# Cross-attention with layernorm followed by a two-expert gated feed-forward layer

A Trainium2 kernel in raw Bass, and a series of changes to it. Each change is traced through the code, then its result is given.

The kernel walks 16 batches in steps of two: one step written out first, a hardware loop of three trips with two steps each, one last step and a tail. Each engine has its own queue, and semaphores order all data between queues. In phase c the tensor engine forms the scores, values and sums of batch c, the scores for the row maxima of batch c + 1 and part of the feed-forward of an earlier pair, while vector, Pool and scalar prepare batch c + 2 (layernorm and a split of q and k into three bf16 parts) and sync moves data. The eight PSUM banks are two for smax, two for st, one for od, two for ff and one for tr, which the transposes of xn and of the maxima share. Most semaphores count once per batch or per head, and `count` turns the loop index and c into an absolute threshold.

## The reference

~~~python
import numpy as np
import jax
import jax.numpy as jnp
def _softmax(x, axis=-1):
    return jax.nn.softmax(x, axis=axis)
def _gelu(x):
    return jax.nn.gelu(x, approximate=True)
def _silu(x):
    return jax.nn.silu(x)
def _sigmoid(x):
    return jax.nn.sigmoid(x)
def _layernorm(x, axis=-1, eps=1e-05):
    m = jnp.mean(x, axis=axis, keepdims=True)
    v = jnp.var(x, axis=axis, keepdims=True)
    return (x - m) / jnp.sqrt(v + eps)
def _scatter_add(tgt, idx, src, axis=0):
    return tgt.at[idx].add(src)
def _segment_sum(src, seg, n):
    return jax.ops.segment_sum(src, seg, n)
kernel_name = 'mk_xattn_ffn_d1_seqx_r8_6cfca1'
def setup_inputs(seed: int=0):
    np.random.seed(seed)
    _w = jnp.asarray
    def _rec_inputs():
        import jax
        import jax.numpy as jnp
        _rk = jax.random.key(seed)
        x = 7.22e-05 + 1 * jax.random.normal(jax.random.fold_in(_rk, 1), (16, 128, 256), jnp.float32)
        _lenS = 128 - jax.random.randint(jax.random.fold_in(_rk, 7), (16,), 0, max(1, 128 // 4) + 1, jnp.int32)
        _lenS2 = 128 - jax.random.randint(jax.random.fold_in(_rk, 8), (16,), 0, max(1, 128 // 4) + 1, jnp.int32)
        _ctx_2048P = jax.random.normal(jax.random.fold_in(_rk, 11), (16, 16, 256), jnp.float32)
        _ctx_2048c = jax.random.dirichlet(jax.random.fold_in(_rk, 511), 0.3 * jnp.ones((16,), jnp.float32), (16, 128))
        _ctx_2048t = jnp.einsum('bsk,bkd->bsd', _ctx_2048c, _ctx_2048P)
        _ctx_2048t = _ctx_2048t * jax.lax.rsqrt(jnp.mean(jnp.square(_ctx_2048t)) + 1e-12) * 0.953939
        ctx_2048 = 4.13588e-05 + 0.999923 * (_ctx_2048t + 0.3 * jax.random.normal(jax.random.fold_in(_rk, 611), (16, 128, 256), jnp.float32))
        return (x, ctx_2048)
    x, ctx_2048 = _rec_inputs()
    def _L0_xattn_setup():
        import jax, jax.numpy as jnp
        import numpy as np
        N_HEAD = 8
        key = jax.random.key(seed)
        k1, k2, k3 = jax.random.split(key, 3)
        B, D, L = (4, 128, 256)
        q = jax.random.normal(k1, (B, D, L), dtype=jnp.float32)
        k = jax.random.normal(k2, (B, D, L), dtype=jnp.float32)
        v = jax.random.normal(k3, (B, D, L), dtype=jnp.float32)
        gamma = jnp.ones((), dtype=jnp.float32)
        return {'q': q, 'k': k, 'v': v, 'gamma': gamma}
    _L0_xattn_all = _L0_xattn_setup()
    _L0_xattn_in = {k: v for k, v in _L0_xattn_all.items() if k in ('gamma',)}
    del _L0_xattn_all
    def _L0_ffn_setup():
        import jax, jax.numpy as jnp
        import numpy as np
        H = 256
        key = jax.random.key(seed)
        ks = jax.random.split(key, 10)
        s = 1.0 / np.sqrt(H)
        x = jax.random.normal(ks[0], (4, 256, H), dtype=jnp.float32)
        Wg = jax.random.uniform(ks[1], (2, H), jnp.float32, -s, s)
        W0a = jax.random.uniform(ks[2], (2 * H, H), jnp.float32, -s, s)
        b0a = jax.random.uniform(ks[3], (2 * H,), jnp.float32, -s, s)
        W0b = jax.random.uniform(ks[4], (H, 2 * H), jnp.float32, -s, s)
        b0b = jax.random.uniform(ks[5], (H,), jnp.float32, -s, s)
        W1a = jax.random.uniform(ks[6], (2 * H, H), jnp.float32, -s, s)
        b1a = jax.random.uniform(ks[7], (2 * H,), jnp.float32, -s, s)
        W1b = jax.random.uniform(ks[8], (H, 2 * H), jnp.float32, -s, s)
        b1b = jax.random.uniform(ks[9], (H,), jnp.float32, -s, s)
        return {'x': x, 'Wg': Wg, 'W0a': W0a, 'b0a': b0a, 'W0b': W0b, 'b0b': b0b, 'W1a': W1a, 'b1a': b1a, 'W1b': W1b, 'b1b': b1b}
    _L0_ffn_all = _L0_ffn_setup()
    _L0_ffn_in = {k: v for k, v in _L0_ffn_all.items() if k in ('Wg', 'W0a', 'b0a', 'W0b', 'b0b', 'W1a', 'b1a', 'W1b', 'b1b')}
    del _L0_ffn_all
    return {'x': x, 'ctx_2048': ctx_2048, 'L0_xattn_gamma': _L0_xattn_in['gamma'], 'L0_ffn_Wg': _L0_ffn_in['Wg'], 'L0_ffn_W0a': _L0_ffn_in['W0a'], 'L0_ffn_b0a': _L0_ffn_in['b0a'], 'L0_ffn_W0b': _L0_ffn_in['W0b'], 'L0_ffn_b0b': _L0_ffn_in['b0b'], 'L0_ffn_W1a': _L0_ffn_in['W1a'], 'L0_ffn_b1a': _L0_ffn_in['b1a'], 'L0_ffn_W1b': _L0_ffn_in['W1b'], 'L0_ffn_b1b': _L0_ffn_in['b1b']}
def reference(x, ctx_2048, L0_xattn_gamma, L0_ffn_Wg, L0_ffn_W0a, L0_ffn_b0a, L0_ffn_W0b, L0_ffn_b0b, L0_ffn_W1a, L0_ffn_b1a, L0_ffn_W1b, L0_ffn_b1b):
    import jax
    import jax.numpy as jnp
    def _L0_xattn_ref(q, k, v, gamma):
        import jax, jax.numpy as jnp
        import numpy as np
        N_HEAD = 8
        B, Dq, Lq = q.shape
        Dv, Lk = (v.shape[-2], v.shape[-1])
        h = N_HEAD
        dq = Dq // h
        dv = Dv // h
        qh = q.reshape(B, h, dq, Lq)
        kh = k.reshape(B, h, dq, Lk)
        vh = v.reshape(B, h, dv, Lk)
        scale = 1.0 / jnp.sqrt(jnp.asarray(dq, dtype=q.dtype))
        qk = jnp.einsum('bhdq,bhdl->bhql', qh, kh) * scale
        sm = jax.nn.softmax(qk, axis=-1)
        ret = jnp.einsum('bhql,bhdl->bhdq', sm, vh)
        ret = ret.reshape(B, Dv, Lq)
        return gamma * ret
    def _L0_ffn_ref(x, Wg, W0a, b0a, W0b, b0b, W1a, b1a, W1b, b1b):
        import jax, jax.numpy as jnp
        import numpy as np
        H = 256
        scores = jax.nn.softmax(jnp.einsum('bsh,eh->bse', x, Wg), axis=-1)
        top_expert = jnp.argmax(scores, axis=-1)
        h0 = jax.nn.gelu(jnp.einsum('bsh,fh->bsf', x, W0a) + b0a, approximate=False)
        out0 = jnp.einsum('bsf,hf->bsh', h0, W0b) + b0b
        h1 = jax.nn.relu(jnp.einsum('bsh,fh->bsf', x, W1a) + b1a)
        out1 = jnp.einsum('bsf,hf->bsh', h1, W1b) + b1b
        mask0 = (top_expert == 0).astype(x.dtype)[..., None]
        return out0 * mask0 + out1 * (1.0 - mask0)
    x = x + _L0_xattn_ref(_layernorm(x, axis=-1), ctx_2048, ctx_2048, L0_xattn_gamma)
    x = x + _L0_ffn_ref(_layernorm(x, axis=-1), L0_ffn_Wg, L0_ffn_W0a, L0_ffn_b0a, L0_ffn_W0b, L0_ffn_b0b, L0_ffn_W1a, L0_ffn_b1a, L0_ffn_W1b, L0_ffn_b1b)
    return x
_drawn_inputs = setup_inputs
def setup_inputs(seed=0):
    import zlib
    import numpy as np
    out = dict(_drawn_inputs(seed))
    spreads = {}
    factors = {'L0_ffn_b0a': 6.217, 'L0_ffn_b0b': 2.916, 'L0_ffn_b1a': 5.067, 'L0_ffn_b1b': 2.784}
    for name, (base, spread) in spreads.items():
        noise = np.random.default_rng([zlib.crc32(name.encode()), seed]).standard_normal(out[name].shape)
        drawn = base * np.exp(spread * noise) if base else spread * noise
        out[name] = jnp.asarray(drawn.astype(out[name].dtype))
    for name, factor in factors.items():
        out[name] = (out[name] * factor).astype(out[name].dtype)
    return out
~~~

## The kernel

This version passes the check below.

~~~python
from contextlib import ExitStack
import concourse.bass as bass
from concourse import mybir
F32 = mybir.dt.float32
BF16 = mybir.dt.bfloat16
ACT = mybir.ActivationFunctionType
ALU = mybir.AluOpType
AX = mybir.AxisListType
B, C, L = 16, 128, 256
HEADS = 8
DH = C // HEADS
LC = L // 128
EXPERTS = 2
HID = 2 * L
HM = HID // 128
UNITS = EXPERTS * HM
PAIR = 2
TOK = PAIR * C
SLOTS = 4
EPS = 1e-5
SCALE = float(DH) ** -0.5
Q_PARTS = (0, 0, 0, 1, 1, 2)
K_PARTS = (0, 1, 2, 0, 1, 0)
STACK = DH * len(Q_PARTS)
ROWS = STACK + 2
STACK_INC = 16 * len(Q_PARTS)
ORDER = (0, 2, 4, 6, 1, 3, 5, 7)
STEPS = B // PAIR
LOOPS = (STEPS - 2) // 2
LAST_C = 5
LD_INC = 4 * 16
def count(i, c, per=1, plus=0):
    return i * (SLOTS * per) + (c * per + plus)
def rounds(i, c, per):
    return i * per + (c // SLOTS + 1) * per
def build(nc, x, ctx, vt_pad, w1, w2, b1, b2, wg, gamma, out):
    with ExitStack() as stack:
        def sb(name, shape, dt=F32):
            return stack.enter_context(nc.sbuf_tensor(name, shape, dt))
        def pb(name, shape, dt=F32):
            return stack.enter_context(nc.psum_tensor(name, shape, dt))
        def sem(name):
            return stack.enter_context(nc.semaphore(name))
        xt = sb("xt", [128, SLOTS, L])
        qk = sb("qk", [128, SLOTS, 2, L])
        vt = sb("vt", [128, SLOTS, LC, HEADS, 32])
        w1t = sb("w1t", [128, LC, EXPERTS, HID])
        w2t = sb("w2t", [128, UNITS, L])
        b1t = sb("b1t", [128, UNITS])
        wgb = sb("wgb", [128, EXPERTS, L])
        gam = sb("gam", [128, 1])
        identf = sb("identf", [128, 128])
        identb = sb("identb", [128, 128], BF16)
        half = sb("half", [128, 2, 32])
        onesb = sb("onesb", [128, 128], BF16)
        power = sb("power", [128, 1])
        bias_f = sb("bias_f", [128, EXPERTS * L])
        bias_r = sb("bias_r", [128, EXPERTS * L])
        bias_p = sb("bias_p", [128, 3, EXPERTS * L], BF16)
        bias_rows = sb("bias_rows", [128, EXPERTS * L], BF16)
        mv1 = sb("mv1", [128, 2, 16])
        mv2 = sb("mv2", [128, 2, 16])
        rest = sb("rest", [128, 2, L])
        parts = sb("parts", [128, 2, 2, 3, L], BF16)
        qkst = sb("qkst", [128, SLOTS, HEADS, 2, L], BF16)
        nmax = sb("nmax", [128, 2, LC, HEADS])
        mparts = sb("mparts", [128, 2, LC, 2, HEADS], BF16)
        mrow = sb("mrow", [2 * HEADS, 2, L], BF16)
        P = sb("P", [128, 2, HEADS, LC, L])
        psum_l = sb("psum_l", [128, 2, HEADS, L])
        rden = sb("rden", [128, L])
        att = sb("att", [128, L])
        x1 = sb("x1", [128, SLOTS, L])
        xn = sb("xn", [128, 2, L])
        gate_prod = sb("gate_prod", [128, 2, L])
        logit = sb("logit", [128, SLOTS, EXPERTS])
        mask = sb("mask", [128, SLOTS, EXPERTS])
        xnT = sb("xnT", [128, 2, LC, TOK])
        hid = sb("hid", [128, 2, UNITS, TOK])
        yt = sb("yt", [128, 2, L])
        y = sb("y", [128, 2, L])
        smax = [pb(f"smax{n}", [128, LC, L]) for n in range(2)]
        st = [pb(f"st{n}", [128, LC, L]) for n in range(2)]
        od = pb("od", [128, 2, L])
        ff = [pb(f"ff{n}", [128, 2, TOK]) for n in range(2)]
        tr = pb("tr", [128, 512])
        tr_x = tr[:, 0:LC * 128].rearrange("p (a t) -> p a t", a=LC)
        tr_m = tr[0:2 * HEADS, 256:384].bitcast(BF16)
        s_ld = [sem(f"s_ld{n}") for n in range(SLOTS)]
        s_w = sem("s_w")
        s_small = sem("s_small")
        s_stk = [sem(f"s_stk{n}") for n in range(SLOTS)]
        s_mst = [sem(f"s_mst{n}") for n in range(SLOTS)]
        s_st = [sem(f"s_st{n}") for n in range(2)]
        s_const = sem("s_const")
        s_ones = sem("s_ones")
        s_bias = sem("s_bias")
        s_stat1, s_aggr1, s_var1, s_rstd1, s_qn = map(sem, ("s_stat1", "s_aggr1", "s_var1", "s_rstd1", "s_qn"))
        s_hi, s_rest, s_mid, s_rest2, s_lo = map(sem, ("s_hi", "s_rest", "s_mid", "s_rest2", "s_lo"))
        s_smax = sem("s_smax")
        s_max = sem("s_max")
        s_mhi, s_mmid = sem("s_mhi"), sem("s_mmid")
        s_mT = sem("s_mT")
        s_mrow = sem("s_mrow")
        s_sc = sem("s_sc")
        s_exp = sem("s_exp")
        s_add = sem("s_add")
        s_pv = sem("s_pv")
        s_rden, s_att, s_x1 = sem("s_rden"), sem("s_att"), sem("s_x1")
        s_stat2, s_aggr2, s_var2, s_rstd2, s_xn = map(sem, ("s_stat2", "s_aggr2", "s_var2", "s_rstd2", "s_xn"))
        s_logit = sem("s_logit")
        s_mask = sem("s_mask")
        s_xT, s_xTc = sem("s_xT"), sem("s_xTc")
        s_g1 = sem("s_g1")
        s_hid = sem("s_hid")
        s_g2 = sem("s_g2")
        s_y0, s_y = sem("s_y0"), sem("s_y")
        block = stack.enter_context(nc.Block())
        def steps(eng, step, tail):
            step(0, 0, first=True)
            with eng.Fori(0, LOOPS) as i:
                step(i, 2)
                step(i, 4)
            step(0, 2 * (STEPS - 1), last=True)
            tail()
        @block.sync
        def _(sp):
            def slot_free(i, c):
                if not (c < SLOTS and isinstance(i, int)):
                    sp.wait_ge(s_x1, count(i, c, 1, -3))
            def load(i, c):
                s = c % SLOTS
                b = count(i, c)
                sp.dma_start(xt[:, s, :], x[b]).then_inc(s_ld[s], 16)
                for n, src in enumerate((x, ctx)):
                    sp.dma_start(qk[:, s, n, :], src[b].rearrange("(h d) l -> d h l", d=DH)).then_inc(s_ld[s], 16)
                sp.dma_start(vt[:, s, :, :, :].rearrange("p a h d -> p (a h d)"), vt_pad[b]).then_inc(s_ld[s], 16)
            def stacks(i, c):
                s = c % SLOTS
                sp.wait_ge(s_lo, count(i, c, 1, 1))
                six = parts[:, c % 2, :, :, :].rearrange("p n a l -> p (n a) l")
                for r, (qp, kp) in enumerate(zip(Q_PARTS, K_PARTS)):
                    sp.dma_start(qkst[DH * r:DH * (r + 1), s, :, :, :],
                                 six[:, qp:kp + 4:kp + 3 - qp, :]).then_inc(s_stk[s], 16)
            def store(i, c):
                sp.wait_ge(s_y, count(i, c, 1, 1))
                sp.wait_ge(s_small, 64)
                sp.dma_start(out[count(i, c)], y[:, c % 2, :]).then_inc(s_st[c % 2], 16)
            def phase(i, c, last=False, ffn=True):
                n_left = B - c if last else SLOTS
                if c % 2 and ffn:
                    store(i, c - 3)
                if n_left > 3:
                    if c == LAST_C and not isinstance(i, int):
                        with sp.If(i < LOOPS - 1):
                            load(nc.s_assert_within(i, 0, LOOPS - 2), c + 3)
                    else:
                        slot_free(i, c + 3)
                        load(i, c + 3)
                if n_left > 2:
                    stacks(i, c + 2)
                if c % 2 and ffn:
                    store(i, c - 2)
            load(0, 0)
            sp.dma_start(bias_f[:, :], b2.partition_broadcast(128)).then_inc(s_small, 16)
            sp.dma_start(gam[:, :], gamma.partition_broadcast(128)).then_inc(s_small, 16)
            sp.dma_start(wgb[:, :, :].rearrange("p a c -> p (a c)"), wg.partition_broadcast(128)).then_inc(s_small, 16)
            sp.dma_start(b1t[:, :], b1).then_inc(s_small, 16)
            load(0, 1)
            load(0, 2)
            stacks(0, 0)
            stacks(0, 1)
            sp.dma_start(w1t[:, :, :, :].rearrange("p a e f -> p (a e f)"), w1).then_inc(s_w, 16)
            sp.dma_start(w2t[:, :, :].rearrange("p u l -> p (u l)"), w2).then_inc(s_w, 16)
            def step(i, c, first=False, last=False):
                phase(i, c, last, not first)
                phase(i, c + 1, last, not first)
            def tail():
                store(0, B - 2)
                store(0, B - 1)
                for n in range(2):
                    sp.wait_ge(s_st[n], 16 * (B // 2 + 1))
            steps(sp, step, tail)
        @block.gpsimd
        def _(pool):
            pool.memset(identf[:, :], 0.0).then_inc(s_const, 1)
            pool.memset(power[:, :], -0.5).then_inc(s_const, 1)
            pool.memset(half[:, :, :], 0.0).then_inc(s_const, 1)
            pool.wait_ge(s_const, 3)
            pool.affine_select(out=identf[:, :], in_=identf[:, :], compare_op=ALU.not_equal, fill=1.0,
                               base=0, pattern=[[-1, 128]], channel_multiplier=1).then_inc(s_const, 1)
            for e in range(2):
                pool.memset(half[:, e, 16 * e:16 * e + 16], 1.0).then_inc(s_const, 1)
            pool.wait_ge(s_const, 6)
            pool.tensor_copy(identb[:, :], identf[:, :]).then_inc(s_const, 1)
            def rstd(i, c, mv, s_var, s_rstd):
                pool.wait_ge(s_var, count(i, c, 1, 1))
                pool.tensor_tensor(mv[:, c % 2, 11:12], mv[:, c % 2, 10:11], power[:, :], ALU.pow).then_inc(s_rstd, 1)
            def rest1(i, c):
                if not (c < 1 and isinstance(i, int)):
                    pool.wait_ge(s_lo, count(i, c))
                pool.wait_ge(s_hi, count(i, c, 1, 1))
                pool.tensor_tensor(rest[:, :, :], qk[:, c % SLOTS, :, :], parts[:, c % 2, :, 0, :],
                                   ALU.subtract).then_inc(s_rest, 1)
            def rest2(i, c):
                pool.wait_ge(s_mid, count(i, c, 1, 1))
                pool.tensor_tensor(parts[:, c % 2, :, 2, :], rest[:, :, :], parts[:, c % 2, :, 1, :],
                                   ALU.subtract).then_inc(s_lo, 1)
            def add(i, c, k):
                h = ORDER[k]
                pool.wait_ge(s_exp, count(i, c, HEADS, k + 1))
                pool.tensor_tensor(psum_l[:, c % 2, h, :], P[:, c % 2, h, 0, :], P[:, c % 2, h, 1, :],
                                   ALU.add).then_inc(s_add, 1)
            for c in range(2):
                rstd(0, c, mv1, s_var1, s_rstd1)
                rest1(0, c)
                rest2(0, c)
            def phase(i, c, last=False):
                prep = not last or c + 2 < B
                if not (c < 2 and isinstance(i, int)):
                    pool.wait_ge(s_pv, count(i, c, 1, -1))
                for k in range(HEADS):
                    if k == 4 and prep:
                        rest1(i, c + 2)
                    if k == 2 and not (c < 1 and isinstance(i, int)):
                        rstd(i, c - 1, mv2, s_var2, s_rstd2)
                    if k == 2 and prep:
                        rstd(i, c + 2, mv1, s_var1, s_rstd1)
                    if k == 7 and prep:
                        rest2(i, c + 2)
                    add(i, c, k)
            def step(i, c, first=False, last=False):
                phase(i, c, last)
                phase(i, c + 1, last)
            steps(pool, step, lambda: rstd(0, B - 1, mv2, s_var2, s_rstd2))
        @block.vector
        def _(dve):
            for n in range(2):
                dve.sem_inc(s_st[n], 16)
            dve.memset(qkst[STACK:ROWS, :, :, 1, :], 1.0).then_inc(s_ones, 1)
            dve.memset(onesb[:, :], 1.0).then_inc(s_ones, 1)
            dve.memset(bias_rows[:, :], 0.0).then_inc(s_ones, 1)
            def stats(i, c, src, mv, s_stat, s_aggr, s_var):
                m = mv[:, c % 2, :]
                dve.bn_stats(m[:, 0:6], src).then_inc(s_stat, 1)
                dve.wait_ge(s_stat, count(i, c, 1, 1))
                dve.memset(m[:, 12:13], 0.0)
                dve.bn_aggr(m[:, 8:10], m[:, 0:6]).then_inc(s_aggr, 1)
                dve.wait_ge(s_aggr, count(i, c, 1, 1))
                dve.tensor_scalar_add(m[:, 10:11], m[:, 9:10], EPS).then_inc(s_var, 1)
            def stats1(i, c):
                s = c % SLOTS
                dve.wait_ge(s_ld[s], rounds(i, c, LD_INC))
                stats(i, c, qk[:, s, 0, :], mv1, s_stat1, s_aggr1, s_var1)
            def normalise(i, c, dst, src, mv, s_rstd, s_done):
                m = mv[:, c % 2, :]
                dve.wait_ge(s_rstd, count(i, c, 1, 1))
                dve.tensor_scalar(dst, src, m[:, 8:9], m[:, 11:12], ALU.subtract, ALU.mult).then_inc(s_done, 1)
            def q_norm(i, c):
                s = c % SLOTS
                normalise(i, c, qk[:, s, 0, :], qk[:, s, 0, :], mv1, s_rstd1, s_qn)
            def take_max(i, c, k):
                dve.wait_ge(s_smax, count(i, c, HEADS, k + 1))
                dve.tensor_reduce(nmax[:, c % 2, :, ORDER[k]], smax[k % 2][:, :, :], AX.X, ALU.max,
                                  negate=True).then_inc(s_max, 1)
            def split_max(i, c):
                dve.wait_ge(s_max, count(i, c + 1, HEADS))
                dve.tensor_copy(mparts[:, c % 2, :, 0, :], nmax[:, c % 2, :, :]).then_inc(s_mhi, 1)
                dve.wait_ge(s_mhi, count(i, c, 1, 1))
                dve.tensor_tensor(mparts[:, c % 2, :, 1, :], nmax[:, c % 2, :, :], mparts[:, c % 2, :, 0, :],
                                  ALU.subtract).then_inc(s_mmid, 1)
            def post_recip(i, c):
                dve.wait_ge(s_pv, count(i, c, 1, 1))
                dve.reciprocal(rden[:, :], od[:, 1, :]).then_inc(s_rden, 1)
            def post_scale(i, c):
                dve.wait_ge(s_rden, count(i, c, 1, 1))
                dve.scalar_tensor_tensor(out=att[:, :], in0=od[:, 0, :], scalar=gam[:, 0:1], in1=rden[:, :],
                                         op0=ALU.mult, op1=ALU.mult).then_inc(s_att, 1)
            def post_add(i, c):
                dve.wait_ge(s_att, count(i, c, 1, 1))
                dve.tensor_tensor(x1[:, c % SLOTS, :], att[:, :], xt[:, c % SLOTS, :], ALU.add).then_inc(s_x1, 1)
            def stats2(i, c):
                dve.wait_ge(s_x1, count(i, c, 1, 1))
                stats(i, c, x1[:, c % SLOTS, :], mv2, s_stat2, s_aggr2, s_var2)
            def x_norm(i, c):
                normalise(i, c, xn[:, c % 2, :], x1[:, c % SLOTS, :], mv2, s_rstd2, s_xn)
            def gate(i, c):
                s = c % SLOTS
                dve.wait_ge(s_xn, count(i, c, 1, 1))
                if not (c < 1 and isinstance(i, int)):
                    dve.wait_ge(s_logit, count(i, c, 2))
                for e in range(EXPERTS):
                    dve.tensor_tensor_reduce(out=gate_prod[:, e, :], in0=xn[:, c % 2, :], in1=wgb[:, e, :],
                                             scale=1.0, scalar=0.0, op0=ALU.mult, op1=ALU.add,
                                             accum_out=logit[:, s, e:e + 1]).then_inc(s_logit, 1)
                dve.wait_ge(s_logit, count(i, c, 2, 2))
                for e, op in enumerate((ALU.is_ge, ALU.is_lt)):
                    dve.tensor_tensor(mask[:, s, e:e + 1], logit[:, s, 0:1], logit[:, s, 1:2], op).then_inc(s_mask, 1)
            def final(i, c):
                s, t = c % SLOTS, c % 2
                dve.wait_ge(s_g2, count(i, c, 1, 1))
                dve.wait_ge(s_mask, count(i, c, 2, 2))
                dve.scalar_tensor_tensor(out=yt[:, t, :], in0=ff[t][:, 0, :], scalar=mask[:, s, 0:1],
                                         in1=x1[:, s, :], op0=ALU.mult, op1=ALU.add).then_inc(s_y0, 1)
                dve.wait_ge(s_y0, count(i, c, 1, 1))
                dve.wait_ge(s_st[t], i * (SLOTS // 2 * 16) + (c // 2 + 1) * 16)
                dve.scalar_tensor_tensor(out=y[:, t, :], in0=ff[t][:, 1, :], scalar=mask[:, s, 1:2],
                                         in1=yt[:, t, :], op0=ALU.mult, op1=ALU.add).then_inc(s_y, 1)
            for c in range(2):
                stats1(0, c)
            for c in range(2):
                q_norm(0, c)
            dve.wait_ge(s_small, 64)
            dve.tensor_copy(bias_p[:, 0, :], bias_f[:, :]).then_inc(s_bias, 1)
            dve.wait_ge(s_bias, 1)
            dve.tensor_tensor(bias_r[:, :], bias_f[:, :], bias_p[:, 0, :], ALU.subtract).then_inc(s_bias, 1)
            dve.wait_ge(s_bias, 2)
            dve.tensor_copy(bias_p[:, 1, :], bias_r[:, :]).then_inc(s_bias, 1)
            dve.wait_ge(s_bias, 3)
            dve.tensor_tensor(bias_p[:, 2, :], bias_r[:, :], bias_p[:, 1, :], ALU.subtract).then_inc(s_bias, 1)
            dve.wait_ge(s_bias, 4)
            dve.wait_ge(s_ones, 3)
            for n in range(3):
                dve.tensor_copy(bias_rows[32 * n:32 * n + 1, :], bias_p[32 * n:32 * n + 1, n, :]).then_inc(s_bias, 1)
            for k in range(HEADS):
                take_max(0, 0, k)
            split_max(0, 0)
            def phase(i, c, last=False, ffn=True):
                n_left = B - c if last else SLOTS
                before = not (c < 1 and isinstance(i, int))
                if before:
                    post_recip(i, c - 1)
                    post_scale(i, c - 1)
                    post_add(i, c - 1)
                    stats2(i, c - 1)
                if n_left > 2:
                    stats1(i, c + 2)
                for k in range(HEADS):
                    if n_left > 1:
                        take_max(i, c + 1, k)
                    if k == c % 2:
                        if before:
                            x_norm(i, c - 1)
                        if n_left > 2:
                            q_norm(i, c + 2)
                    if before and k == 3:
                        gate(i, c - 1)
                    if ffn and c % 2 and k == 5:
                        final(i, c - 3)
                if n_left > 1:
                    split_max(i, c + 1)
                if ffn and c % 2:
                    final(i, c - 2)
            def step(i, c, first=False, last=False):
                phase(i, c, last, not first)
                phase(i, c + 1, last, not first)
            def tail():
                c = B - 1
                post_recip(0, c)
                post_scale(0, c)
                post_add(0, c)
                stats2(0, c)
                x_norm(0, c)
                gate(0, c)
                final(0, B - 2)
                final(0, B - 1)
            steps(dve, step, tail)
        @block.scalar
        def _(act):
            def copy_hi(i, c):
                s = c % SLOTS
                act.wait_ge(s_ld[s], rounds(i, c, LD_INC))
                act.wait_ge(s_qn, count(i, c, 1, 1))
                if not (c < 2 and isinstance(i, int)):
                    act.wait_ge(s_stk[s ^ 2], rounds(i, c - 2, STACK_INC))
                act.activation(parts[:, c % 2, :, 0, :], qk[:, s, :, :], ACT.Copy).then_inc(s_hi, 1)
            def copy_mid(i, c):
                act.wait_ge(s_rest, count(i, c, 1, 1))
                act.activation(parts[:, c % 2, :, 1, :], rest[:, :, :], ACT.Copy).then_inc(s_mid, 1)
            def exp(i, c, k):
                act.wait_ge(s_sc, count(i, c, HEADS, k + 1))
                act.activation(P[:, c % 2, ORDER[k], :, :], st[k % 2][:, :, :], ACT.Exp,
                               scale=SCALE).then_inc(s_exp, 1)
            def copy_max_rows(i, c):
                if not (c < 2 and isinstance(i, int)):
                    act.wait_ge(s_mst[(c - 2) % SLOTS], rounds(i, c - 2, 16))
                act.wait_ge(s_mT, count(i, c, 1, 1))
                act.activation(mrow[:, c % 2, :], tr_m, ACT.Copy).then_inc(s_mrow, 1)
                act.wait_ge(s_mrow, count(i, c, 1, 1))
                act.dma_start(qkst[STACK:ROWS, c % SLOTS, :, 0, :], mrow[:, c % 2, :]).then_inc(s_mst[c % SLOTS], 16)
            def copy_xT(i, c):
                t = c % 2
                act.wait_ge(s_xT, count(i, c, 1, 1))
                act.activation(xnT[:, c // 2 % 2, :, t * C:(t + 1) * C], tr_x, ACT.Copy).then_inc(s_xTc, 1)
            def hidden(i, c, u):
                if u % 2 == 0:
                    act.wait_ge(s_g1, count(i, c, UNITS // 4, u // 2 + 1))
                act.activation(hid[:, c // 2 % 2, u, :], ff[u // 2 % 2][:, u % 2, :],
                               ACT.Gelu if u < HM else ACT.Relu, bias=b1t[:, u:u + 1]).then_inc(s_hid, 1)
            for c in range(2):
                copy_hi(0, c)
                copy_mid(0, c)
            copy_max_rows(0, 0)
            act.wait_ge(s_small, 64)
            def phase(i, c, last=False, ffn=True):
                n_left = B - c if last else SLOTS
                before = not (c < 1 and isinstance(i, int))
                if not (c < 2 and isinstance(i, int)):
                    act.wait_ge(s_pv, count(i, c, 1, -1))
                for k in range(HEADS):
                    exp(i, c, k)
                    if k == 3 and n_left > 2:
                        copy_hi(i, c + 2)
                    if k == 4 and before:
                        copy_xT(i, c - 1)
                    if k == 6 and n_left > 2:
                        copy_mid(i, c + 2)
                    if k == 6 and n_left > 1 and c % 2:
                        copy_max_rows(i, c + 1)
                for u in range(UNITS):
                    if ffn and c % 2 == 0:
                        hidden(i, c - 2, u)
                    if u == 5 and n_left > 1 and c % 2 == 0:
                        copy_max_rows(i, c + 1)
            def step(i, c, first=False, last=False):
                phase(i, c, last, not first)
                phase(i, c + 1, last, not first)
            def tail():
                copy_xT(0, B - 1)
                for u in range(UNITS):
                    hidden(0, B - 2, u)
            steps(act, step, tail)
        @block.tensor
        def _(pe):
            def scores_for_max(i, c, k):
                s, h = c % SLOTS, ORDER[k]
                if k == 0:
                    pe.wait_ge(s_stk[s], rounds(i, c, STACK_INC))
                if not (c < 1 and k < 2 and isinstance(i, int)):
                    pe.wait_ge(s_max, count(i, c, HEADS, k - 1))
                for a in range(LC):
                    mm = pe.matmul(smax[k % 2][:, a, :], qkst[0:STACK, s, h, 0, a * 128:(a + 1) * 128],
                                   qkst[0:STACK, s, h, 1, :], start=True, stop=True)
                mm.then_inc(s_smax, 1)
            def scores(i, c, k):
                s, h = c % SLOTS, ORDER[k]
                if k == 0:
                    pe.wait_ge(s_mst[s], rounds(i, c, 16))
                if not (c < 1 and k < 2 and isinstance(i, int)):
                    pe.wait_ge(s_exp, count(i, c, HEADS, k - 1))
                for a in range(LC):
                    mm = pe.matmul(st[k % 2][:, a, :], qkst[0:ROWS, s, h, 1, a * 128:(a + 1) * 128],
                                   qkst[0:ROWS, s, h, 0, :], start=True, stop=True)
                mm.then_inc(s_sc, 1)
            def values(i, c, g):
                s, heads = c % SLOTS, ORDER[4 * g:4 * g + 4]
                pe.wait_ge(s_exp, count(i, c, HEADS, 4 * g + 4))
                if g == 0:
                    pe.wait_ge(s_ld[s], rounds(i, c, LD_INC))
                    if not (c < 1 and isinstance(i, int)):
                        pe.wait_ge(s_att, count(i, c))
                for a in range(LC):
                    for j, h in enumerate(heads):
                        pe.matmul(od[32 * j:32 * j + 32, 0, :], vt[:, s, a, h, :], P[:, c % 2, h, a, :],
                                  start=g == 0 and a == 0, stop=False)
            def sums(i, c, g):
                pe.wait_ge(s_add, count(i, c, HEADS, 4 * g + 4))
                for j, h in enumerate(ORDER[4 * g:4 * g + 4]):
                    mm = pe.matmul(od[32 * j:32 * j + 32, 1, :], half[:, g, :], psum_l[:, c % 2, h, :],
                                   start=False, stop=g == 1)
                if g == 1:
                    mm.then_inc(s_pv, 1)
            def transpose_max(i, c):
                pe.wait_ge(s_mmid, count(i, c, 1, 1))
                if not (c < 1 and isinstance(i, int)):
                    pe.wait_ge(s_mrow, count(i, c))
                if not (c < 2 and isinstance(i, int)):
                    pe.wait_ge(s_xTc, count(i, c, 1, -1))
                for a in range(LC):
                    mm = pe.transpose(tr_m[:, a * 128:(a + 1) * 128],
                                      mparts[:, c % 2, a, :, :].rearrange("p m h -> p (m h)"), identb[:, :])
                mm.then_inc(s_mT, 1)
            def transpose_x(i, c):
                pe.wait_ge(s_xn, count(i, c, 1, 1))
                if not (c < 1 and isinstance(i, int)):
                    pe.wait_ge(s_xTc, count(i, c))
                for a in range(LC):
                    mm = pe.transpose(tr_x[:, a, :], xn[:, c % 2, a * 128:(a + 1) * 128], identf[:, :])
                mm.then_inc(s_xT, 1)
            def gemm1(i, c, u):
                e, m = divmod(u, HM)
                if u == 0:
                    pe.wait_ge(s_xTc, count(i, c, 1, 2))
                if u >= 4 and u % 2 == 0:
                    pe.wait_ge(s_hid, count(i, c, UNITS // 2, u - 2))
                for a in range(LC):
                    mm = pe.matmul(ff[u // 2 % 2][:, u % 2, :], w1t[:, a, e, m * 128:(m + 1) * 128],
                                   xnT[:, c // 2 % 2, a, :], start=a == 0, stop=a == LC - 1)
                if u % 2:
                    mm.then_inc(s_g1, 1)
            def gemm2(i, c, n):
                t = c % 2
                if n == 0:
                    pe.wait_ge(s_hid, count(i, c - t, UNITS // 2, UNITS))
                    pe.matmul(ff[t][:, :, :], onesb[:, :], bias_rows[:, :], start=True, stop=False)
                for u in (2 * n, 2 * n + 1):
                    mm = pe.matmul(ff[t][:, u // HM, :], hid[:, c // 2 % 2, u, t * C:(t + 1) * C],
                                   w2t[:, u, :], start=False, stop=u == UNITS - 1)
                if n == 3:
                    mm.then_inc(s_g2, 1)
            pe.wait_ge(s_const, 7)
            for k in range(HEADS):
                scores_for_max(0, 0, k)
            transpose_max(0, 0)
            pe.wait_ge(s_ones, 3)
            pe.wait_ge(s_bias, 7)
            pe.wait_ge(s_w, 32)
            def phase(i, c, last=False, ffn=True):
                n_left = B - c if last else SLOTS
                before = not (c < 1 and isinstance(i, int))
                after, even = n_left > 1, c % 2 == 0
                for k in range(HEADS):
                    if ffn and not even:
                        gemm2(i, c - 3 + k // 4, k % 4)
                    scores(i, c, k)
                    if after and even and k >= 3:
                        scores_for_max(i, c + 1, k - 3)
                    if after and not even and 1 <= k <= 4:
                        scores_for_max(i, c + 1, 2 * k - 2)
                        scores_for_max(i, c + 1, 2 * k - 1)
                    if k == (4 if even else 3) and before:
                        transpose_x(i, c - 1)
                    if k == 5:
                        values(i, c, 0)
                        if after and not even:
                            transpose_max(i, c + 1)
                    if k == 6:
                        sums(i, c, 0)
                    if ffn and even and k >= 5:
                        gemm1(i, c - 2, k - 5)
                if even:
                    if after:
                        scores_for_max(i, c + 1, 5)
                    if ffn:
                        gemm1(i, c - 2, 3)
                    values(i, c, 1)
                    for k in (6, 7):
                        if after:
                            scores_for_max(i, c + 1, k)
                        if ffn:
                            gemm1(i, c - 2, k - 2)
                    sums(i, c, 1)
                    if after:
                        transpose_max(i, c + 1)
                    if ffn:
                        gemm1(i, c - 2, 6)
                        gemm1(i, c - 2, 7)
                else:
                    values(i, c, 1)
                    sums(i, c, 1)
            def step(i, c, first=False, last=False):
                phase(i, c, last, not first)
                phase(i, c + 1, last, not first)
            def tail():
                transpose_x(0, B - 1)
                for u in range(UNITS):
                    gemm1(0, B - 2, u)
                for n in range(8):
                    gemm2(0, B - 2 + n // 4, n % 4)
            steps(pe, step, tail)
def kernel(x, ctx_2048, L0_xattn_gamma, L0_ffn_Wg, L0_ffn_W0a, L0_ffn_b0a, L0_ffn_W0b, L0_ffn_b0b,
           L0_ffn_W1a, L0_ffn_b1a, L0_ffn_W1b, L0_ffn_b1b):
    import concourse.bacc as bacc
    import numpy as np
    from concourse.bass_utils import run_bass_kernel_spmd
    f = np.ascontiguousarray
    ctx = np.asarray(ctx_2048)
    v = ctx.reshape(B, HEADS // 2, 2, DH, LC, 128).transpose(0, 5, 4, 1, 2, 3)
    vt_pad = np.zeros((B, 128, LC, HEADS // 2, 2, 32), ctx.dtype)
    for e in range(2):
        vt_pad[:, :, :, :, e, 16 * e:16 * e + 16] = v[:, :, :, :, e]
    w1 = np.stack([np.asarray(L0_ffn_W0a), np.asarray(L0_ffn_W1a)])
    w1 = w1.reshape(EXPERTS, HID, LC, 128).transpose(3, 2, 0, 1)
    w2 = np.stack([np.asarray(L0_ffn_W0b), np.asarray(L0_ffn_W1b)])
    w2 = w2.reshape(EXPERTS, L, HM, 128).transpose(3, 0, 2, 1)
    b1 = np.stack([np.asarray(L0_ffn_b0a), np.asarray(L0_ffn_b1a)]).reshape(UNITS, 128).T
    b2 = np.stack([np.asarray(L0_ffn_b0b), np.asarray(L0_ffn_b1b)])
    arrays = {
        "x": f(x), "ctx": f(ctx), "vt_pad": f(vt_pad.reshape(B, 128, -1)),
        "w1": f(w1.reshape(128, -1)), "w2": f(w2.reshape(128, -1)), "b1": f(b1),
        "b2": f(b2.reshape(-1)), "wg": f(np.asarray(L0_ffn_Wg).reshape(-1)),
        "gamma": f(np.asarray(L0_xattn_gamma).reshape(1)),
    }
    nc = bacc.Bacc("TRN2", target_bir_lowering=False, num_devices=1)
    args = [nc.dram_tensor(f"in_{n}", a.shape, F32, kind="ExternalInput").ap() for n, a in arrays.items()]
    out = nc.dram_tensor("out", (B, C, L), F32, kind="ExternalOutput").ap()
    build(nc, *args, out)
    r = run_bass_kernel_spmd(nc, [{f"in_{n}": a for n, a in arrays.items()}], core_ids=[0])
    return r.results[0]["out"]
~~~

## The check

Each version is built for the chip and then run in the instruction-level simulator with its race detector on. The run must end, and the outputs must be finite and agree with the reference within bounds. A version can fail by a data race (a PSUM bank conflict among them), a semaphore race, a deadlock, NaN or inf, wrong values, a read of memory that it has not written, or a refusal by the build. The simulator fills memory that was never written with NaN and refuses most reads of bytes that still belong to an earlier tile.

## Change 1, to the kernel above

~~~diff
--- before.py
+++ after.py
@@ -500,8 +500,8 @@
                     mm.then_inc(s_g1, 1)
             def gemm2(i, c, n):
                 t = c % 2
+                pe.wait_ge(s_hid, count(i, c - t, UNITS // 2, UNITS if t or n == 3 else UNITS - 2))
                 if n == 0:
-                    pe.wait_ge(s_hid, count(i, c - t, UNITS // 2, UNITS))
                     pe.matmul(ff[t][:, :, :], onesb[:, :], bias_rows[:, :], start=True, stop=False)
                 for u in (2 * n, 2 * n + 1):
                     mm = pe.matmul(ff[t][:, u // HM, :], hid[:, c // 2 % 2, u, t * C:(t + 1) * C],
@@ -520,9 +520,12 @@
                 before = not (c < 1 and isinstance(i, int))
                 after, even = n_left > 1, c % 2 == 0
                 for k in range(HEADS):
+                    if k >= 6:
+                        scores(i, c, k)
                     if ffn and not even:
                         gemm2(i, c - 3 + k // 4, k % 4)
-                    scores(i, c, k)
+                    if k < 6:
+                        scores(i, c, k)
                     if after and even and k >= 3:
                         scores_for_max(i, c + 1, k - 3)
                     if after and not even and 1 <= k <= 4:
~~~

The change gives gemm2 an s_hid wait at every n, with a lower threshold for the even batch's first three calls, and issues scores 6 and 7 ahead of gemm2. Two things are to be checked: whether every hid unit that gemm2 reads, and every read of the ff bank it overwrites, is covered by its s_hid threshold, and whether the new order on the tensor queue leaves no circular wait.

Take the pair of batches 0 and 1. `hidden` raises s_hid eight times for it, u = 0 to 7, and the Trainium skill's page "PSUM — Partial Sum Buffer" calls the ScalarE queue strict FIFO, so 6 means units 0 to 5 are done. For t = 0, n = 0, 1, 2 read units 0–1, 2–3, 4–5 under threshold 6, and n = 3 reads 6–7 under 8. The bias matmul overwrites all of `ff[t]`. `ff[u // 2 % 2]` puts units 0, 1, 4, 5 in ff[0], so its last reader is unit 5, inside 6. For ff[1] the last is unit 7, and t = 1 waits for 8.

In odd phase c, scores 6 and 7 wait for exp 4 and exp 5. Those need scores 4 and 5, plus `copy_hi` and `copy_xT`, fed by q_norm, x_norm and a `transpose_x` at k == 3, all ahead of these points. gemm2 waits only on s_hid, raised from gemm1 and transpose_max calls issued in phase c - 1. Its s_g2 feeds `final`, which the vector queue reaches after that q_norm and x_norm. No circle closes.

Verdict: it passes the check.

Result: the version passed the check.

## Change 2, on top of change 1

~~~diff
--- before.py
+++ after.py
@@ -220,15 +220,15 @@
                 if not (c < 2 and isinstance(i, int)):
                     pool.wait_ge(s_pv, count(i, c, 1, -1))
                 for k in range(HEADS):
-                    if k == 4 and prep:
-                        rest1(i, c + 2)
-                    if k == 2 and not (c < 1 and isinstance(i, int)):
+                    add(i, c, k)
+                    if k == 0 and prep:
+                        rstd(i, c + 2, mv1, s_var1, s_rstd1)
+                    if k == 1 and not (c < 1 and isinstance(i, int)):
                         rstd(i, c - 1, mv2, s_var2, s_rstd2)
                     if k == 2 and prep:
-                        rstd(i, c + 2, mv1, s_var1, s_rstd1)
-                    if k == 7 and prep:
+                        rest1(i, c + 2)
+                    if k == 4 and prep:
                         rest2(i, c + 2)
-                    add(i, c, k)
             def step(i, c, first=False, last=False):
                 phase(i, c, last)
                 phase(i, c + 1, last)
@@ -240,18 +240,19 @@
             dve.memset(qkst[STACK:ROWS, :, :, 1, :], 1.0).then_inc(s_ones, 1)
             dve.memset(onesb[:, :], 1.0).then_inc(s_ones, 1)
             dve.memset(bias_rows[:, :], 0.0).then_inc(s_ones, 1)
-            def stats(i, c, src, mv, s_stat, s_aggr, s_var):
-                m = mv[:, c % 2, :]
-                dve.bn_stats(m[:, 0:6], src).then_inc(s_stat, 1)
+            def stats(i, c, src, mv, s_stat):
+                dve.bn_stats(mv[:, c % 2, 0:6], src).then_inc(s_stat, 1)
+            def aggregate(i, c, mv, s_stat, s_aggr):
                 dve.wait_ge(s_stat, count(i, c, 1, 1))
-                dve.memset(m[:, 12:13], 0.0)
-                dve.bn_aggr(m[:, 8:10], m[:, 0:6]).then_inc(s_aggr, 1)
+                dve.memset(mv[:, c % 2, 12:13], 0.0)
+                dve.bn_aggr(mv[:, c % 2, 8:10], mv[:, c % 2, 0:6]).then_inc(s_aggr, 1)
+            def add_eps(i, c, mv, s_aggr, s_var):
                 dve.wait_ge(s_aggr, count(i, c, 1, 1))
-                dve.tensor_scalar_add(m[:, 10:11], m[:, 9:10], EPS).then_inc(s_var, 1)
+                dve.tensor_scalar_add(mv[:, c % 2, 10:11], mv[:, c % 2, 9:10], EPS).then_inc(s_var, 1)
             def stats1(i, c):
                 s = c % SLOTS
                 dve.wait_ge(s_ld[s], rounds(i, c, LD_INC))
-                stats(i, c, qk[:, s, 0, :], mv1, s_stat1, s_aggr1, s_var1)
+                stats(i, c, qk[:, s, 0, :], mv1, s_stat1)
             def normalise(i, c, dst, src, mv, s_rstd, s_done):
                 m = mv[:, c % 2, :]
                 dve.wait_ge(s_rstd, count(i, c, 1, 1))
@@ -281,7 +282,7 @@
                 dve.tensor_tensor(x1[:, c % SLOTS, :], att[:, :], xt[:, c % SLOTS, :], ALU.add).then_inc(s_x1, 1)
             def stats2(i, c):
                 dve.wait_ge(s_x1, count(i, c, 1, 1))
-                stats(i, c, x1[:, c % SLOTS, :], mv2, s_stat2, s_aggr2, s_var2)
+                stats(i, c, x1[:, c % SLOTS, :], mv2, s_stat2)
             def x_norm(i, c):
                 normalise(i, c, xn[:, c % 2, :], x1[:, c % SLOTS, :], mv2, s_rstd2, s_xn)
             def gate(i, c):
@@ -308,6 +309,8 @@
                                          in1=yt[:, t, :], op0=ALU.mult, op1=ALU.add).then_inc(s_y, 1)
             for c in range(2):
                 stats1(0, c)
+                aggregate(0, c, mv1, s_stat1, s_aggr1)
+                add_eps(0, c, mv1, s_aggr1, s_var1)
             for c in range(2):
                 q_norm(0, c)
             dve.wait_ge(s_small, 64)
@@ -328,13 +331,24 @@
             def phase(i, c, last=False, ffn=True):
                 n_left = B - c if last else SLOTS
                 before = not (c < 1 and isinstance(i, int))
+                prep = n_left > 2
+                if prep:
+                    stats1(i, c + 2)
                 if before:
                     post_recip(i, c - 1)
+                if prep:
+                    aggregate(i, c + 2, mv1, s_stat1, s_aggr1)
+                if before:
                     post_scale(i, c - 1)
+                if prep:
+                    add_eps(i, c + 2, mv1, s_aggr1, s_var1)
+                if before:
                     post_add(i, c - 1)
                     stats2(i, c - 1)
-                if n_left > 2:
-                    stats1(i, c + 2)
+                    aggregate(i, c - 1, mv2, s_stat2, s_aggr2)
+                    add_eps(i, c - 1, mv2, s_aggr2, s_var2)
+                if prep:
+                    q_norm(i, c + 2)
                 for k in range(HEADS):
                     if n_left > 1:
                         take_max(i, c + 1, k)
@@ -409,11 +423,11 @@
                     act.wait_ge(s_pv, count(i, c, 1, -1))
                 for k in range(HEADS):
                     exp(i, c, k)
-                    if k == 3 and n_left > 2:
+                    if k == 2 and n_left > 2:
                         copy_hi(i, c + 2)
                     if k == 4 and before:
                         copy_xT(i, c - 1)
-                    if k == 6 and n_left > 2:
+                    if k == 4 and n_left > 2:
                         copy_mid(i, c + 2)
                     if k == 6 and n_left > 1 and c % 2:
                         copy_max_rows(i, c + 1)
~~~

The change splits the statistics into stats, aggregate and add_eps, interleaves them with the post steps, and moves the preparation of batch c + 2 earlier on three engines. Two things are to be checked: whether the tail issues everything that s_var2 needs before x_norm waits on s_rstd2, and whether q_norm runs once per batch, so that qk and the s_qn count are right.

In the tail, `stats2(0, c)` now issues only bn_stats, and neither `aggregate` nor `add_eps` follows it. The phases call `add_eps` on mv2 for batches 0 to 14, so s_var2 ends at 15. Pool's `rstd(0, B - 1, mv2, s_var2, s_rstd2)` needs 16, and `x_norm(0, c)` needs s_rstd2 at 16. That is a wait without a producer, but it lies after all sixteen phases.

In phase 0, `prep` is true, and `q_norm(i, c + 2)` normalises `qk[:, 2, 0, :]` in place before the k loop. The old block remains: at k == 0, `k == c % 2` holds and `q_norm(i, c + 2)` runs again on the same slot. Both calls wait only for s_rstd1 at 3, which was reached before the first. The first raises s_qn, on which no vector line waits, and the `take_max` between them waits on scores of batch 1.

So the second call reads qk with no wait covering the first call's write. The Trainium skill's page "VectorE: DVE Perf Modes" says that the drain does not make a same-engine read after a write safe, and that AWS's compiler treats such a read as needing a semaphore. On a chip batch 2 would also be normalised twice.

Verdict: it fails with a data race.

Result: the version failed with a data race.

~~~text
RaceCondition: Single-core race (core 0)
READ(qk) without proper synchronization with prior op WRITE(qk) which is DVE instruction #35, but this READ is only synchronized with DVE instructions through #34.
Prior Instruction I-639 : DVE TensorScalarPtr wait:S[s_rstd1]>=3 out=[dt.float32@qk_set+1024:[[2048, 128], [1, 256]]] in=[dt.float32@qk_set+1024:[[2048, 128], [1, 256]], dt.float32@mv1_set+8:[[32, 128], [1, 1]], dt.float32@mv1_set+11:[[32, 128], [1, 1]]] op0=AluOpType.subtract reverse0=False op1=AluOpType.mult reverse1=False apply_transpose=False is_tensor_scalar_addr=False is_scalar_tensor_tensor=False is_tensor_tensor_scan=False negate_second_output=False  update:S[s_qn]++1
[cut]
~~~

## Change 3, on top of change 1

~~~diff
--- before.py
+++ after.py
@@ -220,15 +220,15 @@
                 if not (c < 2 and isinstance(i, int)):
                     pool.wait_ge(s_pv, count(i, c, 1, -1))
                 for k in range(HEADS):
-                    if k == 4 and prep:
-                        rest1(i, c + 2)
-                    if k == 2 and not (c < 1 and isinstance(i, int)):
+                    add(i, c, k)
+                    if k == 0 and prep:
+                        rstd(i, c + 2, mv1, s_var1, s_rstd1)
+                    if k == 1 and not (c < 1 and isinstance(i, int)):
                         rstd(i, c - 1, mv2, s_var2, s_rstd2)
                     if k == 2 and prep:
-                        rstd(i, c + 2, mv1, s_var1, s_rstd1)
-                    if k == 7 and prep:
+                        rest1(i, c + 2)
+                    if k == 4 and prep:
                         rest2(i, c + 2)
-                    add(i, c, k)
             def step(i, c, first=False, last=False):
                 phase(i, c, last)
                 phase(i, c + 1, last)
@@ -240,18 +240,19 @@
             dve.memset(qkst[STACK:ROWS, :, :, 1, :], 1.0).then_inc(s_ones, 1)
             dve.memset(onesb[:, :], 1.0).then_inc(s_ones, 1)
             dve.memset(bias_rows[:, :], 0.0).then_inc(s_ones, 1)
-            def stats(i, c, src, mv, s_stat, s_aggr, s_var):
-                m = mv[:, c % 2, :]
-                dve.bn_stats(m[:, 0:6], src).then_inc(s_stat, 1)
+            def stats(i, c, src, mv, s_stat):
+                dve.bn_stats(mv[:, c % 2, 0:6], src).then_inc(s_stat, 1)
+            def aggregate(i, c, mv, s_stat, s_aggr):
                 dve.wait_ge(s_stat, count(i, c, 1, 1))
-                dve.memset(m[:, 12:13], 0.0)
-                dve.bn_aggr(m[:, 8:10], m[:, 0:6]).then_inc(s_aggr, 1)
+                dve.memset(mv[:, c % 2, 12:13], 0.0)
+                dve.bn_aggr(mv[:, c % 2, 8:10], mv[:, c % 2, 0:6]).then_inc(s_aggr, 1)
+            def add_eps(i, c, mv, s_aggr, s_var):
                 dve.wait_ge(s_aggr, count(i, c, 1, 1))
-                dve.tensor_scalar_add(m[:, 10:11], m[:, 9:10], EPS).then_inc(s_var, 1)
+                dve.tensor_scalar_add(mv[:, c % 2, 10:11], mv[:, c % 2, 9:10], EPS).then_inc(s_var, 1)
             def stats1(i, c):
                 s = c % SLOTS
                 dve.wait_ge(s_ld[s], rounds(i, c, LD_INC))
-                stats(i, c, qk[:, s, 0, :], mv1, s_stat1, s_aggr1, s_var1)
+                stats(i, c, qk[:, s, 0, :], mv1, s_stat1)
             def normalise(i, c, dst, src, mv, s_rstd, s_done):
                 m = mv[:, c % 2, :]
                 dve.wait_ge(s_rstd, count(i, c, 1, 1))
@@ -281,7 +282,7 @@
                 dve.tensor_tensor(x1[:, c % SLOTS, :], att[:, :], xt[:, c % SLOTS, :], ALU.add).then_inc(s_x1, 1)
             def stats2(i, c):
                 dve.wait_ge(s_x1, count(i, c, 1, 1))
-                stats(i, c, x1[:, c % SLOTS, :], mv2, s_stat2, s_aggr2, s_var2)
+                stats(i, c, x1[:, c % SLOTS, :], mv2, s_stat2)
             def x_norm(i, c):
                 normalise(i, c, xn[:, c % 2, :], x1[:, c % SLOTS, :], mv2, s_rstd2, s_xn)
             def gate(i, c):
@@ -308,6 +309,8 @@
                                          in1=yt[:, t, :], op0=ALU.mult, op1=ALU.add).then_inc(s_y, 1)
             for c in range(2):
                 stats1(0, c)
+                aggregate(0, c, mv1, s_stat1, s_aggr1)
+                add_eps(0, c, mv1, s_aggr1, s_var1)
             for c in range(2):
                 q_norm(0, c)
             dve.wait_ge(s_small, 64)
@@ -328,21 +331,29 @@
             def phase(i, c, last=False, ffn=True):
                 n_left = B - c if last else SLOTS
                 before = not (c < 1 and isinstance(i, int))
+                prep = n_left > 2
+                if prep:
+                    stats1(i, c + 2)
                 if before:
                     post_recip(i, c - 1)
+                if prep:
+                    aggregate(i, c + 2, mv1, s_stat1, s_aggr1)
+                if before:
                     post_scale(i, c - 1)
+                if prep:
+                    add_eps(i, c + 2, mv1, s_aggr1, s_var1)
+                if before:
                     post_add(i, c - 1)
                     stats2(i, c - 1)
-                if n_left > 2:
-                    stats1(i, c + 2)
+                    aggregate(i, c - 1, mv2, s_stat2, s_aggr2)
+                    add_eps(i, c - 1, mv2, s_aggr2, s_var2)
+                if prep:
+                    q_norm(i, c + 2)
                 for k in range(HEADS):
                     if n_left > 1:
                         take_max(i, c + 1, k)
-                    if k == c % 2:
-                        if before:
-                            x_norm(i, c - 1)
-                        if n_left > 2:
-                            q_norm(i, c + 2)
+                    if k == c % 2 and before:
+                        x_norm(i, c - 1)
                     if before and k == 3:
                         gate(i, c - 1)
                     if ffn and c % 2 and k == 5:
@@ -360,6 +371,8 @@
                 post_scale(0, c)
                 post_add(0, c)
                 stats2(0, c)
+                aggregate(0, c, mv2, s_stat2, s_aggr2)
+                add_eps(0, c, mv2, s_aggr2, s_var2)
                 x_norm(0, c)
                 gate(0, c)
                 final(0, B - 2)
@@ -409,11 +422,11 @@
                     act.wait_ge(s_pv, count(i, c, 1, -1))
                 for k in range(HEADS):
                     exp(i, c, k)
-                    if k == 3 and n_left > 2:
+                    if k == 2 and n_left > 2:
                         copy_hi(i, c + 2)
                     if k == 4 and before:
                         copy_xT(i, c - 1)
-                    if k == 6 and n_left > 2:
+                    if k == 4 and n_left > 2:
                         copy_mid(i, c + 2)
                     if k == 6 and n_left > 1 and c % 2:
                         copy_max_rows(i, c + 1)
~~~

The change splits the statistics into separate calls, interleaves them with the post steps, and moves q_norm, rest1, rest2, copy_hi and copy_mid earlier. Two things are to be checked: whether q_norm's wait on s_rstd1 ahead of take_max closes no cycle through add, exp and scores, and whether s_hi, s_rest, s_mid and s_lo are each raised by work reachable in the new orders.

Ahead of take_max, `q_norm(i, c + 2)` waits on s_rstd1 for batch c + 2. Pool raises it after add(c, 0), which needs exp(c, 0) and so scores(c, 0). That call waits for the max rows of batch c, for exp(c - 1, 6) and, in an odd phase, for gemm2's s_hid. All of these come from phase c - 1, where split_max(c) also ran. The `rstd` itself needs s_var1, raised by an `add_eps` ahead of q_norm; its `stats1`, now ahead of `post_add(i, c - 1)`, waits for a load sent in phase c - 1 that needs no x1 past batch c - 2. Nothing in the chain lies behind `take_max(i, c + 1, 0)`, so no cycle closes.

s_hi comes from copy_hi after exp 2, fed by that q_norm and by stacks of batch c, sent in phase c - 2. s_rest comes from rest1 after add 2. s_mid comes from copy_mid after exp 4; the copy_xT before it needs x_norm, whose s_rstd2 follows add 1. s_lo comes from rest2 after add 4. Exps 3 and 4 need no add after add 1.

Every count is full: q_norm and mv1's `add_eps` run 2 + 14 = 16 times, mv2's `add_eps` 15 + 1 = 16.

Verdict: it passes the check.

Result: the version passed the check.

## Change 4, on top of change 3

~~~diff
--- before.py
+++ after.py
@@ -513,8 +513,8 @@
                     mm.then_inc(s_g1, 1)
             def gemm2(i, c, n):
                 t = c % 2
-                pe.wait_ge(s_hid, count(i, c - t, UNITS // 2, UNITS if t or n == 3 else UNITS - 2))
                 if n == 0:
+                    pe.wait_ge(s_hid, count(i, c - t, UNITS // 2, UNITS))
                     pe.matmul(ff[t][:, :, :], onesb[:, :], bias_rows[:, :], start=True, stop=False)
                 for u in (2 * n, 2 * n + 1):
                     mm = pe.matmul(ff[t][:, u // HM, :], hid[:, c // 2 % 2, u, t * C:(t + 1) * C],
@@ -533,12 +533,9 @@
                 before = not (c < 1 and isinstance(i, int))
                 after, even = n_left > 1, c % 2 == 0
                 for k in range(HEADS):
-                    if k >= 6:
-                        scores(i, c, k)
                     if ffn and not even:
                         gemm2(i, c - 3 + k // 4, k % 4)
-                    if k < 6:
-                        scores(i, c, k)
+                    scores(i, c, k)
                     if after and even and k >= 3:
                         scores_for_max(i, c + 1, k - 3)
                     if after and not even and 1 <= k <= 4:
~~~

The change returns gemm2 to one s_hid wait for all units at n == 0, and puts every scores call after gemm2 again. Two things are to be checked: whether that single wait covers every later read of hid and both overwrites of ff, and whether holding scores behind it closes no cycle with q_norm, which now waits on s_rstd1 before take_max.

For one pair, `hidden` raises s_hid eight times, and the wait at n == 0 asks for the pair's base plus `UNITS`, which is 8. `c - t` names the same even batch for t = 0 and t = 1. The calls at n = 1, 2, 3 follow n = 0 on the tensor queue, so units 0 to 7 of hid are written before any is read. The eight hidden calls are also the only scalar reads of the pair in ff[0] (units 0, 1, 4, 5) and ff[1] (units 2, 3, 6, 7), so both bias matmuls overwrite banks already read.

In odd phase c, `scores(i, c, 0)` now stands behind s_hid at 8. Hidden 0 to 7 are scalar work of phase c - 1. Their inputs are gemm1 calls of phase c - 1, and the copy_max_rows between units 5 and 6 needs transpose_max(c) and split_max(c), also of phase c - 1.

q_norm of batch c + 2 waits on add(c, 0), exp(c, 0) and scores(c, 0), hence on that phase. Phase c - 1 needs no q_norm past that of batch c + 1, issued earlier. The dependencies run one way.

Verdict: it passes the check.

Result: the version passed the check.

## Change 5, on top of change 3

~~~diff
--- before.py
+++ after.py
@@ -426,7 +426,7 @@
                         copy_hi(i, c + 2)
                     if k == 4 and before:
                         copy_xT(i, c - 1)
-                    if k == 4 and n_left > 2:
+                    if k == 6 and n_left > 2:
                         copy_mid(i, c + 2)
                     if k == 6 and n_left > 1 and c % 2:
                         copy_max_rows(i, c + 1)
~~~

The change moves copy_mid for batch c + 2 on the scalar queue from after exp 4 to after exp 6. Two things are to be checked: whether rest keeps its contents until both copy_mid and rest2 have read it, and whether exp 5 and exp 6 can be reached while rest2, placed after add 4, holds the Pool queue on s_mid.

rest is one buffer. `rest1` of batch c + 2 writes it, copy_mid reads it after s_rest, and `rest2` reads it after s_mid, which copy_mid raises. The next writer, rest1 of batch c + 3, first waits for s_lo at `count(i, c)` of its own batch, so for rest2 of batch c + 2 and, through s_mid, for copy_mid. Both reads end before the overwrite, wherever copy_mid stands between s_rest and s_mid.

While rest2 holds Pool, adds 0 to 4 have been issued. exp 5 needs scores 5, which waits for exp 3; exp 6 needs scores 6, which waits for exp 4. On the tensor queue before scores 6 stand values(c, 0), needing exp 3, and either gemm1's or transpose_max's s_xTc wait, met by the copy_xT after exp 4. In an odd phase that transpose_max also needs split_max, whose scores_for_max calls were issued by k == 4.

sums(c, 0) needs adds 0 to 3 and comes after scores 6. Nothing here needs adds 5 to 7, so exp 6 is reached, copy_mid runs and s_mid frees Pool.

Verdict: it passes the check.

Result: the version passed the check.
